# Edge-count build for the counts path of the first network: one-hot layout, pairing of two node tiles in one matmul, bank layout and buffer placement

A Trainium2 kernel in raw Bass, reviewed for correctness before it was run.

## The reference

~~~python
import numpy as np
import jax
import jax.numpy as jnp
def _softmax(x, axis=-1):
    return jax.nn.softmax(x, axis=axis)
def _gelu(x):
    return jax.nn.gelu(x, approximate=True)
def _silu(x):
    return jax.nn.silu(x)
def _sigmoid(x):
    return jax.nn.sigmoid(x)
def _layernorm(x, axis=-1, eps=1e-05):
    m = jnp.mean(x, axis=axis, keepdims=True)
    v = jnp.var(x, axis=axis, keepdims=True)
    return (x - m) / jnp.sqrt(v + eps)
def _scatter_add(tgt, idx, src, axis=0):
    return tgt.at[idx].add(src)
def _segment_sum(src, seg, n):
    return jax.ops.segment_sum(src, seg, n)
kernel_name = 'mk_gnn_resnorm_d2_gnn_r32_8f750e'
def setup_inputs(seed: int=0):
    np.random.seed(seed)
    _w = jnp.asarray
    def _rec_inputs():
        import jax
        import jax.numpy as jnp
        _gk = jax.random.key(seed)
        x = -0.000202 + 1 * jax.random.normal(jax.random.fold_in(_gk, 1), (3125, 64), jnp.float32)
        _s = jax.random.randint(jax.random.fold_in(_gk, 2), (50000,), 0, 3125, jnp.int32)
        _d = jax.random.randint(jax.random.fold_in(_gk, 3), (50000,), 0, 3125, jnp.int32)
        _loop = jnp.arange(3125, dtype=jnp.int32)
        src = jnp.concatenate([_s, _d, _loop])
        dst = jnp.concatenate([_d, _s, _loop])
        _o = jnp.argsort(dst, stable=True)
        src = src[_o]
        dst = dst[_o]
        return (x, src, dst)
    x, src, dst = _rec_inputs()
    def _L0_gnn_setup():
        import jax, jax.numpy as jnp
        import numpy as np
        N_NODES = 3125
        N_EDGES = 50000
        D = 64
        N_LAYERS = 3
        def _sage_conv(x, src, dst, Wl, Wr, b, n_nodes):
            msgs = x[src]
            summed = jax.ops.segment_sum(msgs, dst, num_segments=n_nodes)
            cnt = jax.ops.segment_sum(jnp.ones(src.shape[0], x.dtype), dst, num_segments=n_nodes)
            agg = summed / jnp.maximum(cnt, 1.0)[:, None]
            return agg @ Wl + x @ Wr + b
        key = jax.random.key(seed)
        k1, k2, k3, k4 = jax.random.split(key, 4)
        x = jax.random.normal(k1, (N_NODES, D), dtype=jnp.float32)
        edge_index = jax.random.randint(k2, (2, N_EDGES), 0, N_NODES, dtype=jnp.int64)
        scale = 1.0 / np.sqrt(D)
        Wl = jax.random.normal(k3, (N_LAYERS, D, D), dtype=jnp.float32) * scale
        Wr = jax.random.normal(k4, (N_LAYERS, D, D), dtype=jnp.float32) * scale
        b = jnp.zeros((N_LAYERS, D), dtype=jnp.float32)
        return {'x': x, 'edge_index': edge_index, 'Wl': Wl, 'Wr': Wr, 'b': b}
    _L0_gnn_all = _L0_gnn_setup()
    _L0_gnn_in = {k: v for k, v in _L0_gnn_all.items() if k in ('Wl', 'Wr', 'b')}
    del _L0_gnn_all
    def _L1_gnn_setup():
        import jax, jax.numpy as jnp
        import numpy as np
        N, E, L, HEADS, HID = (50000, 18750, 4, 8, 128)
        IN_C, OUT_C = (64, 64)
        D_HEAD = HID // HEADS
        def _layer_norm(x, g, b, eps=1e-05):
            m = jnp.mean(x, axis=-1, keepdims=True)
            v = jnp.mean((x - m) ** 2, axis=-1, keepdims=True)
            return (x - m) * jax.lax.rsqrt(v + eps) * g + b
        def _transformer_conv(h, src, dst, Wq, bq, Wk, bk, Wv, bv, Ws, bs, Wbeta):
            n, f = h.shape
            q = (h @ Wq.T + bq)[dst].reshape(-1, HEADS, D_HEAD)
            k = (h @ Wk.T + bk)[src].reshape(-1, HEADS, D_HEAD)
            v = (h @ Wv.T + bv)[src].reshape(-1, HEADS, D_HEAD)
            alpha = jnp.sum(q * k, axis=-1) / float(np.sqrt(D_HEAD))
            amax = jax.ops.segment_max(alpha, dst, num_segments=n)
            ex = jnp.exp(alpha - amax[dst])
            denom = jax.ops.segment_sum(ex, dst, num_segments=n)
            a = ex / (denom[dst] + 1e-16)
            out = jax.ops.segment_sum((a[:, :, None] * v).reshape(-1, f), dst, num_segments=n)
            x_r = h @ Ws.T + bs
            beta = jax.nn.sigmoid(jnp.concatenate([out, x_r, out - x_r], axis=-1) @ Wbeta.T)
            return beta * x_r + (1.0 - beta) * out
        def _forward(x, src, dst, Wi, bi, Wq, bq, Wk, bk, Wv, bv, Ws, bs, Wbeta, ln_g, ln_b, W1, b1, W2, b2, Wo, bo):
            h = jax.nn.gelu(x @ Wi.T + bi, approximate=False)
            for i in range(L):
                res = h
                h = _transformer_conv(h, src, dst, Wq[i], bq[i], Wk[i], bk[i], Wv[i], bv[i], Ws[i], bs[i], Wbeta[i])
                h = _layer_norm(h + res, ln_g[i], ln_b[i])
                res = h
                f = jax.nn.gelu(h @ W1[i].T + b1[i], approximate=False) @ W2[i].T + b2[i]
                h = f + res
            return h @ Wo.T + bo
        key = jax.random.key(seed)
        ks = jax.random.split(key, 24)
        rn = lambda k, shp, s=0.05: jax.random.normal(k, shp, jnp.float32) * s
        x = jax.random.normal(ks[0], (N, IN_C), jnp.float32)
        edge_index = jax.random.randint(ks[1], (2, E), 0, N, dtype=jnp.int64)
        return {'x': x, 'edge_index': edge_index, 'Wi': rn(ks[2], (HID, IN_C)), 'bi': jnp.zeros((HID,), jnp.float32), 'Wq': rn(ks[3], (L, HID, HID)), 'bq': jnp.zeros((L, HID), jnp.float32), 'Wk': rn(ks[4], (L, HID, HID)), 'bk': jnp.zeros((L, HID), jnp.float32), 'Wv': rn(ks[5], (L, HID, HID)), 'bv': jnp.zeros((L, HID), jnp.float32), 'Ws': rn(ks[6], (L, HID, HID)), 'bs': jnp.zeros((L, HID), jnp.float32), 'Wbeta': rn(ks[7], (L, 1, 3 * HID)), 'ln_g': jnp.ones((L, HID), jnp.float32), 'ln_b': jnp.zeros((L, HID), jnp.float32), 'W1': rn(ks[8], (L, 4 * HID, HID)), 'b1': jnp.zeros((L, 4 * HID), jnp.float32), 'W2': rn(ks[9], (L, HID, 4 * HID)), 'b2': jnp.zeros((L, HID), jnp.float32), 'Wo': rn(ks[10], (OUT_C, HID)), 'bo': jnp.zeros((OUT_C,), jnp.float32)}
    _L1_gnn_all = _L1_gnn_setup()
    _L1_gnn_in = {k: v for k, v in _L1_gnn_all.items() if k in ('Wi', 'bi', 'Wq', 'bq', 'Wk', 'bk', 'Wv', 'bv', 'Ws', 'bs', 'Wbeta', 'ln_g', 'ln_b', 'W1', 'b1', 'W2', 'b2', 'Wo', 'bo')}
    del _L1_gnn_all
    return {'x': x, 'src': src, 'dst': dst, 'L0_gnn_Wl': _L0_gnn_in['Wl'], 'L0_gnn_Wr': _L0_gnn_in['Wr'], 'L0_gnn_b': _L0_gnn_in['b'], 'L1_gnn_Wi': _L1_gnn_in['Wi'], 'L1_gnn_bi': _L1_gnn_in['bi'], 'L1_gnn_Wq': _L1_gnn_in['Wq'], 'L1_gnn_bq': _L1_gnn_in['bq'], 'L1_gnn_Wk': _L1_gnn_in['Wk'], 'L1_gnn_bk': _L1_gnn_in['bk'], 'L1_gnn_Wv': _L1_gnn_in['Wv'], 'L1_gnn_bv': _L1_gnn_in['bv'], 'L1_gnn_Ws': _L1_gnn_in['Ws'], 'L1_gnn_bs': _L1_gnn_in['bs'], 'L1_gnn_Wbeta': _L1_gnn_in['Wbeta'], 'L1_gnn_ln_g': _L1_gnn_in['ln_g'], 'L1_gnn_ln_b': _L1_gnn_in['ln_b'], 'L1_gnn_W1': _L1_gnn_in['W1'], 'L1_gnn_b1': _L1_gnn_in['b1'], 'L1_gnn_W2': _L1_gnn_in['W2'], 'L1_gnn_b2': _L1_gnn_in['b2'], 'L1_gnn_Wo': _L1_gnn_in['Wo'], 'L1_gnn_bo': _L1_gnn_in['bo']}
def reference(x, src, dst, L0_gnn_Wl, L0_gnn_Wr, L0_gnn_b, L1_gnn_Wi, L1_gnn_bi, L1_gnn_Wq, L1_gnn_bq, L1_gnn_Wk, L1_gnn_bk, L1_gnn_Wv, L1_gnn_bv, L1_gnn_Ws, L1_gnn_bs, L1_gnn_Wbeta, L1_gnn_ln_g, L1_gnn_ln_b, L1_gnn_W1, L1_gnn_b1, L1_gnn_W2, L1_gnn_b2, L1_gnn_Wo, L1_gnn_bo):
    import jax
    import jax.numpy as jnp
    def _L0_gnn_ref(x, edge_index, Wl, Wr, b):
        import jax, jax.numpy as jnp
        import numpy as np
        N_NODES = 3125
        N_EDGES = 50000
        D = 64
        N_LAYERS = 3
        def _sage_conv(x, src, dst, Wl, Wr, b, n_nodes):
            msgs = x[src]
            summed = jax.ops.segment_sum(msgs, dst, num_segments=n_nodes)
            cnt = jax.ops.segment_sum(jnp.ones(src.shape[0], x.dtype), dst, num_segments=n_nodes)
            agg = summed / jnp.maximum(cnt, 1.0)[:, None]
            return agg @ Wl + x @ Wr + b
        src, dst = (edge_index[0], edge_index[1])
        n = x.shape[0]
        h = x
        for i in range(N_LAYERS - 1):
            h = _sage_conv(h, src, dst, Wl[i], Wr[i], b[i], n)
            h = jax.nn.relu(h)
        h = _sage_conv(h, src, dst, Wl[-1], Wr[-1], b[-1], n)
        return h
    def _L1_gnn_ref(x, edge_index, Wi, bi, Wq, bq, Wk, bk, Wv, bv, Ws, bs, Wbeta, ln_g, ln_b, W1, b1, W2, b2, Wo, bo):
        import jax, jax.numpy as jnp
        import numpy as np
        N, E, L, HEADS, HID = (50000, 18750, 4, 8, 128)
        IN_C, OUT_C = (64, 64)
        D_HEAD = HID // HEADS
        def _layer_norm(x, g, b, eps=1e-05):
            m = jnp.mean(x, axis=-1, keepdims=True)
            v = jnp.mean((x - m) ** 2, axis=-1, keepdims=True)
            return (x - m) * jax.lax.rsqrt(v + eps) * g + b
        def _transformer_conv(h, src, dst, Wq, bq, Wk, bk, Wv, bv, Ws, bs, Wbeta):
            n, f = h.shape
            q = (h @ Wq.T + bq)[dst].reshape(-1, HEADS, D_HEAD)
            k = (h @ Wk.T + bk)[src].reshape(-1, HEADS, D_HEAD)
            v = (h @ Wv.T + bv)[src].reshape(-1, HEADS, D_HEAD)
            alpha = jnp.sum(q * k, axis=-1) / float(np.sqrt(D_HEAD))
            amax = jax.ops.segment_max(alpha, dst, num_segments=n)
            ex = jnp.exp(alpha - amax[dst])
            denom = jax.ops.segment_sum(ex, dst, num_segments=n)
            a = ex / (denom[dst] + 1e-16)
            out = jax.ops.segment_sum((a[:, :, None] * v).reshape(-1, f), dst, num_segments=n)
            x_r = h @ Ws.T + bs
            beta = jax.nn.sigmoid(jnp.concatenate([out, x_r, out - x_r], axis=-1) @ Wbeta.T)
            return beta * x_r + (1.0 - beta) * out
        def _forward(x, src, dst, Wi, bi, Wq, bq, Wk, bk, Wv, bv, Ws, bs, Wbeta, ln_g, ln_b, W1, b1, W2, b2, Wo, bo):
            h = jax.nn.gelu(x @ Wi.T + bi, approximate=False)
            for i in range(L):
                res = h
                h = _transformer_conv(h, src, dst, Wq[i], bq[i], Wk[i], bk[i], Wv[i], bv[i], Ws[i], bs[i], Wbeta[i])
                h = _layer_norm(h + res, ln_g[i], ln_b[i])
                res = h
                f = jax.nn.gelu(h @ W1[i].T + b1[i], approximate=False) @ W2[i].T + b2[i]
                h = f + res
            return h @ Wo.T + bo
        src, dst = (edge_index[0], edge_index[1])
        return _forward(x, src, dst, Wi, bi, Wq, bq, Wk, bk, Wv, bv, Ws, bs, Wbeta, ln_g, ln_b, W1, b1, W2, b2, Wo, bo)
    edge_index = jnp.stack([src, dst])
    x = _layernorm(x + _L0_gnn_ref(x, edge_index, L0_gnn_Wl, L0_gnn_Wr, L0_gnn_b), axis=-1)
    x = _layernorm(x + _L1_gnn_ref(x, edge_index, L1_gnn_Wi, L1_gnn_bi, L1_gnn_Wq, L1_gnn_bq, L1_gnn_Wk, L1_gnn_bk, L1_gnn_Wv, L1_gnn_bv, L1_gnn_Ws, L1_gnn_bs, L1_gnn_Wbeta, L1_gnn_ln_g, L1_gnn_ln_b, L1_gnn_W1, L1_gnn_b1, L1_gnn_W2, L1_gnn_b2, L1_gnn_Wo, L1_gnn_bo), axis=-1)
    return x
_drawn_inputs = setup_inputs
def setup_inputs(seed=0):
    import zlib
    import numpy as np
    out = dict(_drawn_inputs(seed))
    spreads = {'L0_gnn_b': (0.0, 0.1),
     'L1_gnn_bi': (0.0, 0.1),
     'L1_gnn_bq': (0.0, 0.8),
     'L1_gnn_bk': (0.0, 0.8),
     'L1_gnn_bv': (0.0, 0.1),
     'L1_gnn_bs': (0.0, 0.1),
     'L1_gnn_ln_g': (1.0, 0.2),
     'L1_gnn_ln_b': (0.0, 0.1),
     'L1_gnn_b1': (0.0, 0.1),
     'L1_gnn_b2': (0.0, 0.1),
     'L1_gnn_bo': (0.0, 0.1)}
    factors = {'L1_gnn_Wk': 2.859}
    for name, (base, spread) in spreads.items():
        noise = np.random.default_rng([zlib.crc32(name.encode()), seed]).standard_normal(out[name].shape)
        drawn = base * np.exp(spread * noise) if base else spread * noise
        out[name] = jnp.asarray(drawn.astype(out[name].dtype))
    for name, factor in factors.items():
        out[name] = (out[name] * factor).astype(out[name].dtype)
    return out
~~~

## The kernel before

This version passed the check below.

Parts that the change does not touch are left out, as marked.

~~~python
from contextlib import ExitStack
import concourse.bass as bass
from concourse import mybir
ALU = mybir.AluOpType
ACT = mybir.ActivationFunctionType
AX = mybir.AxisListType
F32 = mybir.dt.float32
BF16 = mybir.dt.bfloat16
I32 = mybir.dt.int32
P = 128
def build(nc, t_in, out):
    N, D = t_in["x"].shape
    E = t_in["src"].shape[0]
    HID = t_in["wqkvs"].shape[1]
    LS, LT = t_in["wlr"].shape[0], t_in["wqkvs"].shape[0]
    FF = t_in["w1t"].shape[2]
    HEADS = 8
    DH = HID // HEADS
    VW = DH + 1
    KV = HID + HEADS * VW
    FC = FF // P
    T = -(-N // P)
    NP = T * P
    LAST = N - (T - 1) * P
    DUMMY = NP
    CH = 8
    CH_LOG = 3
    NB = 4
    GMAX = 2 * T + E // CH + NB
    EJ = -(-E // P)
    EL = E - (P - 1) * EJ
    JB = next(j for j in range(32, 0, -1) if EJ % (2 * j) == 0)
    HN = -(-N // 64)
    DEG_CLAMP = 4095.0
    NEG = -1.0e30
    ZW = 512
    Z_STORES = 16 * (3 + -(-((E + CH) // ZW) // P))
    G = next(g for g in (5, 4, 3, 2, 1) if T % g == 0)
    LAG = G + 2
    RESULTS = ((0, T - G), (T - G, T))
    SS = 64
    SC = SS // CH
    LO = 32
    HI = NP // LO
    PAIRS = -(-T // 2)
    Q = 32
    W_LOADS = 16 * (2 + LT + 2 + 1 + 6 + 2)
    ctx = ExitStack()
    with ctx:
        def sb(name, shape, dt=F32):
            return ctx.enter_context(nc.sbuf_tensor(name, shape, dt))
        def ps(name):
            return ctx.enter_context(nc.psum_tensor(name, [P, 512], F32))
        def sem(name):
            return ctx.enter_context(nc.semaphore(name))
        def dram(name, shape, dt=F32):
            return nc.dram_tensor(name, shape, dt, kind="Internal").ap()
        src_run = dram("src_run", (2 * E + CH + P,), I32)
        natural = dram("natural", (3, 64 * 64))
        posrec = dram("posrec", (NP, 4), I32)
        slot_ids = dram("slot_ids", (GMAX + NB, P, CH), I32)
        xtab = dram("xtab", (NP + 1, D))
        kvtab = dram("kvtab", (NP + 1, KV))
        counts = dram("counts", (2 * PAIRS, HI, P * LO), BF16)
        diff_i = sb("diff_i", [P, P], I32)
        ident = sb("ident", [P, P])
        upper = sb("upper", [P, P])
        iota64_i = sb("iota64_i", [P, P], I32)
        iota64 = sb("iota64", [P, P], BF16)
        iota8 = sb("iota8", [P, CH])
        node_i = sb("node_i", [P, T], I32)
        nodekey_i = sb("nodekey_i", [64, 64], I32)
        nodekey = sb("nodekey", [64, 64])
        zeros = sb("zeros", [P, ZW])
# ... lines 75 to 82 left out
        meta_i = sb("meta_i", [1, 4], I32)
        pool_a = sb("pool_a", [P, NB * CH * KV])
        pool_b = sb("pool_b", [P, T * KV])
        dst_i = pool_b[:, 0:EJ].bitcast(I32)
        dhi_i = pool_b[:, EJ:2 * EJ].bitcast(I32)
# ... lines 88 to 90 left out
        src_i = pool_b[:, 5 * EJ:6 * EJ].bitcast(I32)
        s_a, s_b, s_m, s_n = (pool_a[:, P * i:P * i + P] for i in range(4))
        s_at, s_bt = (pool_a[0:64, P * i:P * i + P] for i in (4, 5))
        s_next = pool_a[0:64, 6 * P:6 * P + 64]
        s_before = pool_a[:, 7 * P:8 * P]
# ... lines 96 to 167 left out
        rstd = sb("rstd", [P, T])
        h1 = sb("h1", [P, G, HID])
        hs = sb("hs", [P, G, HID])
        turned_work = sb("turned_work", [P, 2 * G * P + 2 * FC * P])
        h1T = turned_work[:, 0:G * P]
        hT = turned_work[:, G * P:2 * G * P]
        gT = turned_work[:, 2 * G * P:].rearrange("p (u c k) -> p u c k", u=2, c=FC)
        triw = sb("triw", [P, G, 3 * HID])
        NC = G
        free_a = arena[:, :, :, :].rearrange("p a t d -> p (a t d)")
        def half(base, at, n):
            return base[:, at:at + n // 2].bitcast(BF16)
        cw = P * LO // 2
        in_a = 3 * T * HID // cw
        where = [(free_a, i * cw) for i in range(in_a)] + [(pool_a, 5 * LO * D // 2 + i * cw) for i in range(NC - in_a)]
        cnt = [half(space, at, P * LO)[0:HI, :].rearrange("a (d b) -> a d b", b=LO) for space, at in where[:NC]]
        xnat = pool_a[0:HI, 0:LO * D].rearrange("a (b f) -> a b f", b=LO)
        x3 = half(pool_a, LO * D, LO * 3 * D)[0:HI, :].rearrange("a (b c f) -> a b c f", b=LO, c=3)
        slot_f = pool_a[:, 0:T * SS].rearrange("p (t s) -> p t s", s=SS)
        slot_v = pool_a[:, T * SS:2 * T * SS].rearrange("p (t s) -> p t s", s=SS)
        raw64 = pool_a[:, 2 * T * SS:3 * T * SS].bitcast(I32).rearrange("p (t s) -> p t s", s=SS)
        slot_i = pool_a[:, 3 * T * SS:4 * T * SS].bitcast(I32).rearrange("p (t s) -> p t s", s=SS)
        a_at = 0
        halves = free_a[:, a_at:a_at + 2 * 2 * PAIRS * SS].rearrange("p (c t s) -> p c t s", c=2, s=SS)
        a_at += 2 * 2 * PAIRS * SS
        halvesT = half(free_a, a_at, PAIRS * 2 * P).rearrange("p (k c d) -> p k c d", k=PAIRS, c=2)
        a_at += PAIRS * P
        hots = []
        for _ in range(2):
            hots.append((half(free_a, a_at, Q * HI).rearrange("p (d a) -> p d a", a=HI),
                         half(free_a, a_at + Q * HI // 2, Q * LO).rearrange("p (d b) -> p d b", b=LO)))
            a_at += Q * (HI + LO) // 2
        assert a_at <= 3 * T * HID
        SL = (T * SS + (NB - 1) * CH)
        slot_list = pool_b[:, T * D:T * D + SL].bitcast(I32)
        cq = half(pool_b, T * D + SL, 4 * Q * LO)[0:HI, :].rearrange("a (v c f) -> a v c f", v=2, c=2)
        psum = [ps(f"psum{i}") for i in range(8)]
        p_hist, p_t, p_y = psum[0:3]
        p_big = [psum[4 + (2 if i == G - 1 else i % 2)] for i in range(G)]
        p_turn = psum[0:2]
        p_wide = psum[2:4]
        p_f2 = psum[4:6]
        p_acc = psum[6]
        p_t2 = psum[7]
        names = """const_pool const_dve dst_free dst_ld src_ld zero_st hot_ready hot_used hist_done pre_ready pre_done
            nat_ready nat_st nat_ld nat_ldb nat_turned rec_ready rec_st pos_ld deg_ready degT_done cnt_ready base_done
            meta_ready run_ready raw_in ids_ready ids_stored xgath x_ready x_st w_ld catp catt catc mm_done out_ready
            out_st past_wait ones_ready b1_done b1_used w1_ld kv_ready kv_st d_ready e_done z_ready z_done var_ready
            std_done h1_ready h1_turned h1T_ready f1_done g_done f2_done hs_ready hs_turned hT_ready proj_done
            x1_ready x1_turned xT_ready hi_done hi_ready fvar_ready fstd_done w_ready sum_done acc_saved raw64_ld
            lists_ready lists_st halves_ready halves_turned halvesT_ready hot2_ready hot2_used next_ld src_i_ld
            disorder_ready s_hot s_turned s_copied s_product s_placed s_stored cq_ready xnat_ld x3_ready big_done""".split()
        S = {n: sem(n) for n in names}
        raw_ld = [sem(f"raw_ld{u}") for u in range(NB)]
        ids_st = [sem(f"ids_st{u}") for u in range(NB)]
        SG, TR = [([sem(f"{w}_ids_ld{u}") for u in range(NB)], [sem(f"{w}_rows_ld{u}") for u in range(NB)],
                   sem(f"{w}_chunk_done"), sem(f"{w}_gathered")) for w in ("sage", "tran")]
        cq_st = [sem(f"cq_st{v}") for v in range(2)]
        cnt_ld = [sem(f"cnt_ld{i}") for i in range(NC)]
        def base(eng, t):
# ... lines 228 to 244 left out
        def _(sp):
# ... lines 246 to 259 left out
            for r in range(0, rows, P):
                m = min(P, rows - r)
                sp.dma_start(src_run[E + r * ZW:E + (r + m) * ZW].rearrange("(p j) -> p j", j=ZW), zi[0:m, :]).then_inc(S["zero_st"], 16)
            sp.dma_start(src_run[E + rows * ZW:2 * E + CH].rearrange("(p j) -> p j", p=1), zi[0:1, 0:n_tail - rows * ZW]).then_inc(S["zero_st"], 16)
            sp.dma_start(xtab[N:NP + 1, :], zeros[0:NP + 1 - N, 0:D]).then_inc(S["zero_st"], 16)
            sp.dma_start(kvtab[DUMMY:DUMMY + 1, :], zeros[0:1, 0:KV]).then_inc(S["zero_st"], 16)
            sp.dma_start(wlr[:, :, :], t_in["wlr"].rearrange("l k n -> k l n")).then_inc(S["w_ld"], 16)
            sp.dma_start(wqkvs[:, 0:LT, :], t_in["wqkvs"].rearrange("l k n -> k l n")).then_inc(S["w_ld"], 16)
# ... lines 268 to 289 left out
            total = chunk_total(sp)
            def feed(sems, layers, before=None, halves=False):
                ids_ld, rows_ld, chunk_done, gathered = sems
                sp.sem_inc(chunk_done, NB)
# ... lines 294 to 334 left out
            def lists_and_counts():
                sp.wait_ge(S["lists_ready"], 1)
                with sp.Fori(0, T) as t:
                    lo = base(sp, t)
                    with sp.Fori(lo, base(sp, t + 1)) as g:
                        at = (t * SS + (g - lo) * CH).with_bounds(min_val=0, max_val=SL - CH)
                        sp.dma_start(slot_ids[bass.ds(g, 1), :, :].rearrange("a p s -> (a p) s"), slot_list[:, bass.ds(at, CH)]).then_inc(S["lists_st"], 16)
                with sp.Fori(0, PAIRS) as k:
                    for v in range(4):
                        wait_count(sp, S["cq_ready"], 4 * k + (v + 3))
                        sp.dma_start(counts[bass.ds(2 * k, 2), :, v * Q * LO:(v + 1) * Q * LO].rearrange("c a f -> a c f"), cq[:, v % 2, :, :]).then_inc(cq_st[v % 2], 16)
                for v in range(2):
                    sp.wait_ge(cq_st[v], 16 * 2 * PAIRS)
                wait_count(sp, S["lists_st"], total * 16)
            def counts_in():
                with sp.Fori(0, LS) as layer:
                    with sp.If(layer > 0):
                        wait_count(sp, S["x_st"], layer * (16 * T))
                        wait_count(sp, S["mm_done"], layer * T)
                    sp.dma_start(xnat.rearrange("a b f -> a (b f)"), xtab[0:NP, :].rearrange("(a b) f -> a (b f)", b=LO)).then_inc(S["xnat_ld"], 16)
                    load_counts(layer)
            def load_counts(layer):
# ... lines 357 to 374 left out
        def _(pool):
# ... lines 376 to 392 left out
            def run_by_chunk():
                with pool.Fori(0, total, NB) as g:
                    for u in range(NB):
                        wait_count(pool, S["run_ready"], g + (u + 1))
                        pool.indirect_dma_start(raw[:, u, :], None, runs,
                                                bass.IndirectOffsetOnAxis(ap=run_i[:, u, :], axis=0)).then_inc(raw_ld[u], 16)
            def gather_all_slots(sems, layer, table, rows):
                ids_ld, rows_ld = sems[0:2]
                with pool.Fori(0, total, NB) as g:
# ... lines 402 to 408 left out
            for reg in landed:
                pool.reg_mov(reg, 0)
            def gather(sems, layer, table, rows):
                ids_ld, rows_ld = sems[0:2]
                whole = whole_chunks(pool)
# ... lines 414 to 426 left out
            def all_read(sems, layer):
                for u in range(NB):
                    wait_count(pool, sems[1][u], 16 * CH * ((layer + 1) * total // NB))
            def store(table, rows, ready, stored, count):
                for t in range(T):
                    wait_count(pool, ready, count * T + (t + 1))
                    pool.indirect_dma_start(table, bass.IndirectOffsetOnAxis(ap=posn[:, t, 0:1], axis=0),
                                            rows[:, t, :], None).then_inc(stored, 16)
                wait_count(pool, stored, count * (16 * T) + 16 * T)
            with pool.If(disordered(pool) > 0):
# ... lines 437 to 468 left out
        def _(dve):
# ... lines 470 to 563 left out
            def mask_by_chunk():
                with dve.Fori(0, T) as t:
                    dve.drain()
                    nc.vector.tensor_copy(left[:, :], deg_pos[:, bass.ds(t, 1)])
                    with dve.Fori(base(dve, t), base(dve, t + 1)) as g:
# ... lines 569 to 577 left out
                        dve.drain()
                        nc.vector.tensor_scalar(ids_out[:, bass.ds(u, 1), :], rawf[:, :], float(DUMMY), None, ALU.add).then_inc(S["ids_ready"], 1)
            def sage_output(t, layer):
                wait_count(dve, S["mm_done"], layer * T + t + 1)
# ... lines 582 to 597 left out
                        dve.drain()
                        nc.vector.tensor_scalar(cat[:, 0:D], agg[:, :], inv_cnt[:, bass.ds(t, 1)], None, ALU.mult)
                        nc.vector.tensor_copy(cat[:, D:2 * D], xp[:, bass.ds(t, 1), :])
                        dve.drain().then_inc(S["catp"], 1)
                        sage_output(t, layer)
            def build_counts():
                dve.wait_ge(S["raw64_ld"], 16 * T)
                nc.vector.tensor_scalar(slot_f, raw64, 1.0, None, ALU.add)
                nc.vector.tensor_tensor(slot_v, iota64[:, 0:SS].unsqueeze(1).to_broadcast((P, T, SS)),
                                        deg_pos[:, :].unsqueeze(2).to_broadcast((P, T, SS)), ALU.is_lt)
                nc.vector.memset(slot_list[:, T * SS:SL], DUMMY)
                nc.vector.memset(halves[:, 0, T:2 * PAIRS, :], -1.0)
                nc.vector.memset(halves[:, 1, T:2 * PAIRS, :], -1.0)
                dve.drain()
                nc.vector.tensor_tensor(slot_f, slot_f, slot_v, ALU.mult)
                dve.drain()
                nc.vector.tensor_scalar(slot_v, slot_v, -float(DUMMY + 1), float(DUMMY), ALU.mult, ALU.add)
                nc.vector.tensor_scalar(slot_i, slot_f, -1.0, None, ALU.add)
                dve.drain()
                nc.vector.tensor_tensor(slot_list[:, 0:T * SS].rearrange("p (t s) -> p t s", s=SS), slot_f, slot_v, ALU.add)
                dve.drain().then_inc(S["lists_ready"], 1)
                nc.vector.tensor_scalar(raw64, slot_i, LO.bit_length() - 1, None, ALU.arith_shift_right)
                dve.drain()
                nc.vector.tensor_copy(halves[:, 0, 0:T, :], raw64)
                nc.vector.tensor_scalar(slot_i, slot_i, LO - 1, None, ALU.bitwise_and)
                dve.drain()
                nc.vector.tensor_copy(halves[:, 1, 0:T, :], slot_i)
                dve.drain().then_inc(S["halves_ready"], 1)
                dve.wait_ge(S["halvesT_ready"], PAIRS)
                with dve.Fori(0, PAIRS) as k:
                    for v in range(4):
                        wait_count(dve, S["hot2_used"], 4 * k + (v + 1))
                        for c, n in ((0, HI), (1, LO)):
                            ins = nc.vector.tensor_tensor(
                                hots[v % 2][c], iota64[:, 0:n].unsqueeze(1).to_broadcast((P, Q, n)),
                                halvesT[:, bass.ds(k, 1), c, v * Q:(v + 1) * Q].rearrange("p a d -> p (a d)").unsqueeze(2).to_broadcast((P, Q, n)),
                                ALU.is_equal)
                        ins.then_inc(S["hot2_ready"], 1)
            def sage_by_counts():
                with dve.Fori(0, LS) as layer:
                    wait_count(dve, S["xnat_ld"], 16 * layer + 16)
                    for c in range(3):
                        nc.vector.tensor_copy(x3[:, :, c, :], xnat)
                        dve.drain()
                        if c < 2:
                            nc.vector.tensor_tensor(xnat, xnat, x3[:, :, c, :], ALU.subtract)
                            dve.drain()
                    dve.drain().then_inc(S["x3_ready"], 1)
                    with dve.Fori(0, T // G) as j:
                        for i in range(G):
                            t = j * G + i
                            wait_count(dve, S["big_done"], layer * T + t + (NC + 1))
                            nc.vector.tensor_reduce(agg[:, :], p_big[i][:, 0:3 * D].rearrange("p (c f) -> p f c", c=3), AX.X, ALU.add)
                            dve.drain()
                            nc.vector.tensor_scalar(cat[:, 0:D], agg[:, :], inv_cnt[:, bass.ds(t, 1)], None, ALU.mult)
                            nc.vector.tensor_copy(cat[:, D:2 * D], xp[:, bass.ds(t, 1), :])
                            dve.drain().then_inc(S["catp"], 1)
                            sage_output(t, layer)
            def place_edges():
                nc.vector.tensor_copy(s_next, off_nat[:, :])
                nc.vector.tensor_scalar(s_before, diff_i[:, :], 0.0, None, ALU.is_lt)
                nc.vector.tensor_scalar(s_col[:, 4:5], diff_i[:, 0:1], -1.0, float(2 * E + CH), ALU.mult, ALU.add)
                with dve.Fori(0, EJ) as j:
                    at = bass.ds(j, 1)
                    dve.drain()
                    nc.vector.tensor_scalar(s_a[:, 0:64], iota64[:, 0:64], dhi[:, at], None, ALU.is_equal)
                    nc.vector.tensor_scalar(s_b[:, 0:64], iota64[:, 0:64], dlo[:, at], None, ALU.is_equal)
                    nc.vector.tensor_copy(s_src, src_i[:, at])
                    nc.vector.tensor_scalar(s_col[:, 2:3], dhi[:, at], 0.0, None, ALU.is_ge)
                    nc.vector.tensor_scalar(s_col[:, 3:4], dhi[:, at], 0.0, s_col[:, 4:5], ALU.is_lt, ALU.mult)
                    dve.drain().then_inc(S["s_hot"], 1)
                    wait_count(dve, S["s_turned"], j + 1)
                    nc.vector.tensor_copy(s_at, psum[1][0:64, 0:P])
                    nc.vector.tensor_copy(s_bt, psum[1][0:64, P:2 * P])
                    dve.drain().then_inc(S["s_copied"], 1)
                    wait_count(dve, S["s_product"], j + 1)
                    nc.vector.tensor_copy(s_n, psum[4][:, 0:P])
                    nc.vector.tensor_tensor(s_b[:, 64:128], psum[2][:, 0:64], s_b[:, 0:64], ALU.mult)
                    dve.drain()
                    nc.vector.tensor_tensor(s_m, psum[3][:, 0:P], s_n, ALU.mult)
                    nc.vector.tensor_reduce(s_col[:, 0:1], s_b[:, 64:128], AX.X, ALU.add)
                    dve.drain()
# ... lines 680 to 748 left out
            def scores(g, ql, layer):
# ... lines 750 to 761 left out
                nc.vector.tensor_tensor(delta[:, this, :, :].rearrange("p a h s -> p (a h) s"), score[:, this, :, :].rearrange("p a h s -> p (a h) s"),
                                        score[:, other, :, CH:CH + 1].rearrange("p a h s -> p (a h) s").to_broadcast((P, HEADS, CH + 1)), ALU.subtract).then_inc(S["d_ready"], 1)
            def weigh(g, ql, sums):
                u, v = g % NB, g % 2
# ... lines 766 to 883 left out
            for n, (lo, hi) in enumerate(RESULTS):
                wait_count(dve, S["kv_ready"], LT * T + hi)
                dve.drain()
                nc.vector.scalar_tensor_tensor(out=y_all[:, lo:hi, :], in0=q_all[:, lo:hi, 0:D], scalar=float(DH) ** 0.5, in1=x0[:, lo:hi, :],
                                               op0=ALU.mult, op1=ALU.add)
                dve.drain()
# ... lines 890 to 903 left out
        @block.scalar
        def _(act):
            act.wait_ge(S["meta_ready"], 1)
            def run_starts():
                act.sem_inc(S["ids_stored"], NB)
                with act.Fori(0, T) as t:
                    act.drain()
                    nc.scalar.activation(run_at[:, :], off_pos[:, bass.ds(t, 1)], ACT.Copy)
                    with act.Fori(base(act, t), base(act, t + 1)) as g:
                        wait_count(act, S["ids_stored"], g + 1)
                        act.drain()
                        nc.scalar.activation(run_i[:, bass.ds(g % NB, 1), :], run_at[:, :], ACT.Copy).then_inc(S["run_ready"], 1)
                        nc.scalar.activation(run_at[:, :], run_at[:, :], ACT.Copy, bias=float(CH))
            def counts_out():
                for k in range(PAIRS):
                    act.wait_ge(S["halves_turned"], k + 1)
                    nc.scalar.copy(halvesT[:, k, :, :].rearrange("p c d -> p (c d)"), psum[k % 2][:, 0:2 * P]).then_inc(S["halvesT_ready"], 1)
                act.sem_inc(S["cq_ready"], 2)
                with act.Fori(0, PAIRS) as k:
                    for v in range(4):
                        if v < 2:
                            with act.If(k > 0):
                                wait_count(act, cq_st[v], 32 * k)
                        else:
                            wait_count(act, cq_st[v - 2], 32 * k + 16)
                        wait_count(act, S["hot2_used"], 4 * k + (v + 3))
                        for b in range(4):
                            nc.scalar.copy(cq[:, v % 2, b // 2, b % 2 * 512:(b % 2 + 1) * 512], psum[4 * (v % 2) + b][0:HI, :])
                        act.drain().then_inc(S["cq_ready"], 1)
            def turned_cats():
                with act.Fori(0, LS * T) as n:
                    wait_count(act, S["catt"], n + 1)
                    nc.scalar.copy(catT[:, :], p_t[:, 0:P]).then_inc(S["catc"], 1)
            with act.If(base(act, 1) > SC):
                run_starts()
                turned_cats()
            with act.Else():
                counts_out()
                turned_cats()
            act.wait_ge(S["var_ready"], 1)
            nc.scalar.activation(std[:, :], std[:, :], ACT.Sqrt)
            act.drain().then_inc(S["std_done"], 1)
            def turned(i, src, dst, name_in, name_out, n):
                wait_count(act, S[name_in], n + 1)
                nc.scalar.copy(dst[:, i * P:(i + 1) * P], src[:, 0:P]).then_inc(S[name_out], 1)
            def projections(t, n, bank):
                wait_count(act, S["proj_done"], n + 1)
                ts = bass.ds(t, 1)
                p = p_wide[bank]
                nc.scalar.activation(q_all[:, ts, :], p[:, 0:HID], ACT.Copy, scale=float(DH) ** -0.5)
                nc.scalar.activation(kvn[:, ts, 0:HID], p[:, HID:2 * HID], ACT.Copy)
                nc.scalar.activation(kvn[:, ts, HID:KV].rearrange("p a (h w) -> p (a h) w", w=VW)[:, :, 0:DH],
                                     p[:, 2 * HID:3 * HID].rearrange("p (h w) -> p h w", w=DH), ACT.Copy)
                nc.scalar.activation(r_all[:, ts, :], p[:, 3 * HID:4 * HID], ACT.Copy)
                act.drain().then_inc(S["kv_ready"], 1)
# ... lines 959 to 985 left out
            def save_sum(i, ql, n):
                wait_count(act, S["sum_done"], ql + n + 2)
                nc.scalar.copy(acc[:, i, :], p_acc[:, 0:HEADS * VW]).then_inc(S["acc_saved"], 1)
                act.drain().then_inc(S["sum_done"], 1)
            def gate_exp(m):
# ... lines 991 to 997 left out
            def first_turned(j):
                for i in range(G):
                    wait_count(act, S["x1_turned"], j * G + (i + 1))
                    nc.scalar.copy(h1T[0:D, i * P:(i + 1) * P], p_turn[i % 2][0:D, 0:P]).then_inc(S["xT_ready"], 1)
            def first_gelu(j):
                wait_count(act, S["hi_ready"], j + 1)
# ... lines 1004 to 1066 left out
            result_deviations(1)
        @block.tensor
        def _(pe):
            pe.wait_ge(S["const_dve"], 2)
            zb = zeros[:, 0:32].bitcast(BF16)
            pe.sem_inc(S["hot_used"], 2)
            nc.tensor.matmul(p_hist[0:64, 0:64], zb, zb, start=True, stop=False)
            with pe.Fori(0, EJ // (2 * JB)) as i:
                for u in range(2):
                    wait_count(pe, S["hot_ready"], 2 * i + (u + 1))
                    for j in range(JB):
                        mm = nc.tensor.matmul(p_hist[0:HN, 0:64], hot_hi[u][:, 0:HN, j], hot_lo[u][:, :, j], start=False, stop=False)
                    mm.then_inc(S["hot_used"], 1)
            nc.tensor.matmul(p_hist[0:64, 0:64], zb, zb, start=False, stop=True).then_inc(S["hist_done"], 1)
            pe.wait_ge(S["pre_ready"], 1)
            nc.tensor.matmul(p_y[0:64, 0:1], upper[0:64, 0:64], rowsum[:, 0:1], start=True, stop=True).then_inc(S["pre_done"], 1)
            pe.wait_ge(S["nat_ld"], 48)
            for i in range(3):
                nc.tensor.transpose(p_t[:, i * T:(i + 1) * T], nat_row[:, i, :], ident[0:T, 0:T]).then_inc(S["nat_turned"], 1)
            pe.wait_ge(S["deg_ready"], 1)
            nc.tensor.transpose(p_t[0:T, 0:P], deg_pos[:, :], ident[:, :]).then_inc(S["degT_done"], 1)
            pe.wait_ge(S["cnt_ready"], 1)
            pe.wait_ge(S["disorder_ready"], 1)
            nc.tensor.matmul(p_y[0:1, 64:65], disorder[:, 0:1], disorder[:, 1:2], start=True, stop=True)
            nc.tensor.matmul(p_y[0:1, 0:T + 1], chunks_f[0:T, 1:2], upper[0:T, 0:T + 1], start=True, stop=True).then_inc(S["base_done"], 1)
            pe.wait_ge(S["w_ld"], W_LOADS)
            def turn_cat(n):
                wait_count(pe, S["catp"], n)
                nc.tensor.transpose(p_t[:, 0:P], cat[:, :], ident[:, :]).then_inc(S["catt"], 1)
            def times_weights(layer, n):
                wait_count(pe, S["catc"], n)
                nc.tensor.matmul(p_y[:, 0:D], catT[:, :], wlr[:, bass.ds(layer, 1), :], start=True, stop=True).then_inc(S["mm_done"], 1)
            def count_edges():
                pe.wait_ge(S["halves_ready"], 1)
                for k in range(PAIRS):
                    if k >= 2:
                        pe.wait_ge(S["halvesT_ready"], k - 1)
                    for c in range(2):
                        tr = nc.tensor.transpose(psum[k % 2][:, c * P:(c + 1) * P], halves[:, c, 2 * k:2 * k + 2, :].rearrange("p t s -> p (t s)"), ident[:, :])
                    tr.then_inc(S["halves_turned"], 1)
                pe.sem_inc(S["hot2_used"], 2)
                with pe.Fori(0, PAIRS) as k:
                    for v in range(4):
                        wait_count(pe, S["hot2_ready"], 4 * k + (v + 1))
                        wait_count(pe, S["cq_ready"], 4 * k + (v + 1))
                        for d in range(Q):
                            for c in range(2):
                                rows = slice(SS * c, SS * c + SS)
                                mm = nc.tensor.matmul(psum[4 * (v % 2) + 2 * c + d // 16][0:HI, d % 16 * LO:(d % 16 + 1) * LO],
                                                      hots[v % 2][0][rows, d, :], hots[v % 2][1][rows, d, :], start=True, stop=True)
                        mm.then_inc(S["hot2_used"], 1)
            def aggregate():
                pe.sem_inc(S["big_done"], NC)
                with pe.Fori(0, LS) as layer:
                    wait_count(pe, S["x3_ready"], layer + 1)
                    with pe.Fori(0, T // G) as j:
                        for i in range(G):
                            n = layer * T + j * G + i
                            wait_count(pe, cnt_ld[i], (layer * (T // G) + j) * 16 + 16)
                            for b in range(LO):
                                if b == LO * 3 // 4:
                                    if i:
                                        turn_cat(n)
                                    else:
                                        with pe.If(j > 0):
                                            turn_cat(n)
                                mm = nc.tensor.matmul(p_big[i][:, 0:3 * D], cnt[i][:, :, b], x3[:, b, :, :].rearrange("a c f -> a (c f)"),
                                                      start=(b == 0), stop=(b == LO - 1))
                            mm.then_inc(S["big_done"], 1)
                            if i:
                                times_weights(layer, n)
                            else:
                                with pe.If(j > 0):
                                    times_weights(layer, n)
                    turn_cat((layer + 1) * T)
                    times_weights(layer, (layer + 1) * T)
            pe.wait_ge(S["meta_ready"], 1)
            with pe.If(disordered(pe) > 0):
                with pe.Fori(0, EJ) as j:
                    wait_count(pe, S["s_hot"], j + 1)
                    nc.tensor.transpose(psum[1][0:64, 0:P], s_a[:, 0:64], ident[:, :])
                    nc.tensor.transpose(psum[1][0:64, P:2 * P], s_b[:, 0:64], ident[:, :]).then_inc(S["s_turned"], 1)
                    wait_count(pe, S["s_copied"], j + 1)
                    nc.tensor.matmul(psum[2][:, 0:64], s_at, s_next, start=True, stop=True)
                    nc.tensor.matmul(psum[3][:, 0:P], s_at, s_at, start=True, stop=True)
                    nc.tensor.matmul(psum[4][:, 0:P], s_bt, s_bt, start=True, stop=True)
                    nc.tensor.matmul(psum[5][0:64, 0:64], s_a[:, 0:64], s_b[:, 0:64], start=True, stop=True).then_inc(S["s_product"], 1)
            with pe.If(base(pe, 1) > SC):
                with pe.Fori(0, LS) as layer:
# ... lines 1156 to 1158 left out
            with pe.Else():
                count_edges()
                aggregate()
            nc.tensor.transpose(p_t2[:, 0:LT * FC], b1_row[:, :], ident[0:LT * FC, 0:LT * FC]).then_inc(S["b1_done"], 1)
            pe.wait_ge(S["ones_ready"], 1)
            pe.sem_inc(S["acc_saved"], 1)
            pe.sem_inc(S["sum_done"], 1)
            for name in ("h1_turned", "h1T_ready", "f1_done", "g_done", "f2_done"):
                pe.sem_inc(S[name], LAG)
            nc.tensor.matmul(p_acc[:, 0:HEADS * VW], ident[:, :], zeros[:, 0:HEADS * VW], start=True, stop=True).then_inc(S["sum_done"], 1)
            def turn(i, states, bank, name_in, count, name_out, rows=P):
                if count is not None:
                    wait_count(pe, S[name_in], count)
                nc.tensor.transpose(p_turn[bank][0:rows, 0:P], states[:, i, 0:rows], ident[:, :]).then_inc(S[name_out], 1)
            def project(i, layer, n, bank):
                wait_count(pe, S["hT_ready"], n + 1)
                nc.tensor.matmul(p_wide[bank][:, :], ones_row[:, :], bqkvs_row[:, bass.ds(layer, 1), :], start=True, stop=False)
                nc.tensor.matmul(p_wide[bank][:, :], hT[:, i * P:(i + 1) * P], wqkvs[:, bass.ds(layer, 1), :],
                                 start=False, stop=True).then_inc(S["proj_done"], 1)
            def project_all(layer, n):
                for i in range(G):
# ... lines 1180 to 1188 left out
            def inner(i, n, bank):
                wait_count(pe, S["h1T_ready"], n + 1)
                for c in range(FC):
                    mm = nc.tensor.matmul(p_wide[bank][:, c * P:(c + 1) * P], w1[:, c * P:(c + 1) * P], h1T[:, i * P:(i + 1) * P],
                                          start=True, stop=True)
                mm.then_inc(S["f1_done"], 1)
            def outer(i, layer, n):
                wait_count(pe, S["g_done"], n + 1)
                nc.tensor.matmul(column(i), ones_row[:, :], b2_row[:, bass.ds(layer, 1), :], start=True, stop=False)
                for c in range(FC):
                    mm = nc.tensor.matmul(column(i), gT[:, i % 2, c, :], w2[:, bass.ds(layer, 1), c, :], start=False, stop=(c == FC - 1))
                mm.then_inc(S["f2_done"], 1)
            def add_chunk(g, ql):
                wait_count(pe, S["w_ready"], ql + 1)
                for s in range(CH + 1):
                    mm = nc.tensor.matmul(p_acc[:, 0:HEADS * VW], ident[:, :], wv[:, bass.ds(g % 2, 1), s, :],
                                          start=(s == 0), stop=(s == CH))
                mm.then_inc(S["sum_done"], 1)
            def first_products(j):
                for i in range(G):
# ... lines 1209 to 1211 left out
                for i in range(G):
                    wait_count(pe, S["xT_ready"], j * G + (i + 1))
                    nc.tensor.matmul(column(i), h1T[0:D, i * P:(i + 1) * P], wi[:, :], start=True, stop=True).then_inc(S["hi_done"], 1)
            first_products(0)
            with pe.Fori(0, T // G - 1) as j:
# ... lines 1217 to 1271 left out
def kernel(**inputs):
# ... lines 1273 to 1293 left out
    for name, v in given.items():
        v = np.ascontiguousarray(v)
        arrays["in_" + name] = v
        t_in[name] = nc.dram_tensor("in_" + name, v.shape, mb.dt.from_np(v.dtype), kind="ExternalInput").ap()
    out = nc.dram_tensor("out_0", a["x"].shape, mb.dt.float32, kind="ExternalOutput").ap()
# ... lines 1299 to 1302 left out
~~~

## The change

The count matrices are built from one-hot matrices of the high and low parts of each source id. The change handles both node tiles of a pair in one 128-row matmul: the odd tile's low part is raised by `LO`, so its counts land in columns 32 to 63. This halves the matmuls in `count_edges`. The one-hots are laid out with the node innermost and compared against a prebuilt grid, so both Vector inputs are unit-stride bf16. The second one-hot buffer and the grid move into `pool_a`, which the slot arrays no longer fully need, and the Scalar copies unscramble the new bank order.

~~~diff
--- before.py
+++ after.py
@@ -43,8 +43,9 @@
     LO = 32
     HI = NP // LO
     PAIRS = -(-T // 2)
     Q = 32
+    DB = Q // 4
     W_LOADS = 16 * (2 + LT + 2 + 1 + 6 + 2)
     ctx = ExitStack()
     with ctx:
         def sb(name, shape, dt=F32):
@@ -191,14 +192,15 @@
         halves = free_a[:, a_at:a_at + 2 * 2 * PAIRS * SS].rearrange("p (c t s) -> p c t s", c=2, s=SS)
         a_at += 2 * 2 * PAIRS * SS
         halvesT = half(free_a, a_at, PAIRS * 2 * P).rearrange("p (k c d) -> p k c d", k=PAIRS, c=2)
         a_at += PAIRS * P
-        hots = []
-        for _ in range(2):
-            hots.append((half(free_a, a_at, Q * HI).rearrange("p (d a) -> p d a", a=HI),
-                         half(free_a, a_at + Q * HI // 2, Q * LO).rearrange("p (d b) -> p d b", b=LO)))
-            a_at += Q * (HI + LO) // 2
-        assert a_at <= 3 * T * HID
+        hot_w = Q * (HI + 2 * LO) // 2
+        hots = [(half(space, at, Q * HI).rearrange("p (a d) -> p a d", d=Q),
+                 half(space, at + Q * HI // 2, Q * 2 * LO).rearrange("p (b d) -> p b d", d=Q))
+                for space, at in ((free_a, a_at), (pool_a, 0))]
+        grid2 = half(pool_a, 4 * T * SS, HI * Q).rearrange("p (a d) -> p a d", d=Q)
+        assert a_at + hot_w <= 3 * T * HID and hot_w <= 2 * T * SS and 2 * LO <= HI
+        assert 4 * T * SS + HI * Q // 2 <= NB * CH * KV and 2 * SS == P
         SL = (T * SS + (NB - 1) * CH)
         slot_list = pool_b[:, T * D:T * D + SL].bitcast(I32)
         cq = half(pool_b, T * D + SL, 4 * Q * LO)[0:HI, :].rearrange("a (v c f) -> a v c f", v=2, c=2)
         psum = [ps(f"psum{i}") for i in range(8)]
@@ -621,17 +623,21 @@
                 nc.vector.tensor_copy(halves[:, 0, 0:T, :], raw64)
                 nc.vector.tensor_scalar(slot_i, slot_i, LO - 1, None, ALU.bitwise_and)
                 dve.drain()
                 nc.vector.tensor_copy(halves[:, 1, 0:T, :], slot_i)
+                dve.drain()
+                second = halves[:, 1, :, :].rearrange("p (k c) s -> p k c s", c=2)[:, :, 1, :]
+                nc.vector.tensor_scalar(second, second, float(LO), None, ALU.add)
+                nc.vector.tensor_copy(grid2, iota64[:, 0:HI].unsqueeze(2).to_broadcast((P, HI, Q)))
                 dve.drain().then_inc(S["halves_ready"], 1)
                 dve.wait_ge(S["halvesT_ready"], PAIRS)
                 with dve.Fori(0, PAIRS) as k:
                     for v in range(4):
                         wait_count(dve, S["hot2_used"], 4 * k + (v + 1))
-                        for c, n in ((0, HI), (1, LO)):
+                        for c, n in ((0, HI), (1, 2 * LO)):
                             ins = nc.vector.tensor_tensor(
-                                hots[v % 2][c], iota64[:, 0:n].unsqueeze(1).to_broadcast((P, Q, n)),
-                                halvesT[:, bass.ds(k, 1), c, v * Q:(v + 1) * Q].rearrange("p a d -> p (a d)").unsqueeze(2).to_broadcast((P, Q, n)),
+                                hots[v % 2][c], grid2[:, 0:n, :],
+                                halvesT[:, bass.ds(k, 1), c, v * Q:(v + 1) * Q].rearrange("p a d -> p (a d)").unsqueeze(1).to_broadcast((P, n, Q)),
                                 ALU.is_equal)
                         ins.then_inc(S["hot2_ready"], 1)
             def sage_by_counts():
                 with dve.Fori(0, LS) as layer:
@@ -927,9 +933,10 @@
                         else:
                             wait_count(act, cq_st[v - 2], 32 * k + 16)
                         wait_count(act, S["hot2_used"], 4 * k + (v + 3))
                         for b in range(4):
-                            nc.scalar.copy(cq[:, v % 2, b // 2, b % 2 * 512:(b % 2 + 1) * 512], psum[4 * (v % 2) + b][0:HI, :])
+                            nc.scalar.copy(cq[:, v % 2, :, b * DB * LO:(b + 1) * DB * LO].rearrange("a c (d l) -> a c d l", l=LO),
+                                           psum[4 * (v % 2) + b][0:HI, :].rearrange("a (d c l) -> a c d l", c=2, l=LO))
                         act.drain().then_inc(S["cq_ready"], 1)
             def turned_cats():
                 with act.Fori(0, LS * T) as n:
                     wait_count(act, S["catt"], n + 1)
@@ -1109,12 +1116,10 @@
                     for v in range(4):
                         wait_count(pe, S["hot2_ready"], 4 * k + (v + 1))
                         wait_count(pe, S["cq_ready"], 4 * k + (v + 1))
                         for d in range(Q):
-                            for c in range(2):
-                                rows = slice(SS * c, SS * c + SS)
-                                mm = nc.tensor.matmul(psum[4 * (v % 2) + 2 * c + d // 16][0:HI, d % 16 * LO:(d % 16 + 1) * LO],
-                                                      hots[v % 2][0][rows, d, :], hots[v % 2][1][rows, d, :], start=True, stop=True)
+                            mm = nc.tensor.matmul(psum[4 * (v % 2) + d // DB][0:HI, d % DB * 2 * LO:(d % DB + 1) * 2 * LO],
+                                                  hots[v % 2][0][:, :, d], hots[v % 2][1][:, :, d], start=True, stop=True)
                         mm.then_inc(S["hot2_used"], 1)
             def aggregate():
                 pe.sem_inc(S["big_done"], NC)
                 with pe.Fori(0, LS) as layer:
~~~

## The check

The check is the build for the chip, then a run in the instruction-level simulator with its race detector on. The run must end, and the outputs must be finite and agree with the reference within bounds. The ways it can end:

A. it passes
B. a data race: two accesses to the same memory (SBUF, PSUM or DRAM) that nothing orders, a PSUM bank conflict among them
C. a semaphore race: a wait that different increments can meet, or an increment or clear that is not ordered with a wait and can change what the wait sees
D. deadlock or hang: instructions wait on each other for ever, whether the build finds the cycle, the simulator stops, or the run times out
E. NaN or inf turns up in an output or on the way
F. wrong values: finite, but they differ from the reference by more than the check allows
G. a read of memory that was never written or still holds another tile's data, or an access out of bounds
H. the build refuses the kernel: no space, an operand or instruction that the hardware rules do not allow, or a check of the builder such as low-precision accumulation
I. the chip stops the program with an error

## The review, before the run

Sizes: T=25, NP=3200, LO=32, HI=100, PAIRS=13, SS=64, Q=32, DB=8, NB·CH·KV=8448, 3·T·HID=9600. Degrees are about 33 on average, so `base(1) > SC` should be false and the changed branch runs.

**Reuse of `pool_a`, the riskiest part.** `hots[1]` takes columns 0..2624, over `slot_f` (0..1600) and `slot_v` (1600..3200).
- Both are last read by the Vector engine when it writes `slot_list`. A drain and the `halvesT_ready` wait follow before the first `hots[1]` write, so this is safe.
- `grid2` takes 6400..8000, just past `slot_i` (4800..6400), and ends inside 8448.

Later writers of the same bytes are the `xnat` DMA (0..2048), `x3` (2048..5120) and `cnt[4]` (5120..7168).
- The DMAs follow `sp.wait_ge(cq_st[v], 16 * 2 * PAIRS)`.
- The chain behind that wait is last one-hot, `hot2_ready`, matmul, `hot2_used`, Scalar copy, `cq_ready`, store, `cq_st`. It covers the PE's last read of `hots[1]` and the Vector engine's last read of `grid2`.
- `x3` is written by the Vector engine after `xnat_ld`.

**`free_a`.** a_at is 3328+1664=4992 and hot_w is 2624, so `hots[0]` ends at 7616. The old pair ended at 9216, so no new bytes are touched. Every assert holds: 7616≤9600, 2624≤3200, 64≤100, 8000≤8448, 128=128.

**Semaphores.** No count changed. With n=4k+v:
- The Vector engine waits `hot2_used` ≥ n+1 with two credits, so group n-2 has released that buffer.
- The PE waits `cq_ready` ≥ n+1, so copy n-2 has emptied the four banks.
- The Scalar engine waits n+3, so group n has finished.
- The increment still sits on the last matmul and on the second one-hot instruction, as in the version that passed.

**PSUM.** Node d goes to bank 4·(v%2)+d//8, columns (d%8)·64..+64. Over 32 nodes this fills four whole banks on partitions 0..99, exactly what the copies read. Each matmul is its own start/stop group on disjoint columns. Clearing the bank's written bits, as the Trainium skill's "PSUM — Partial Sum Buffer" describes for a first matmul, leaves the data alone, and nothing accumulates between matmuls. Opposite parities of v use opposite bank sets.

**Pairing.** `halves[:, c, 2 * k:2 * k + 2, :]` transposes to rows 0..63 for tile 2k and 64..127 for tile 2k+1. `second` picks odd t through `(k c)` with c=1, after a drain, and is finished before `halves_ready`. Even-tile rows match only low values 0..31 and odd-tile rows only 32..63, so the halves do not mix.

**Padding.** An empty slot has high part -1, which matches nothing in 0..99. Its low part of 31 or 63 is multiplied by zero. Padding tile 25 is memset to -1 in both parts, and its low part becomes 31, also harmless. No unwritten element enters the 128-row contraction.

**Copy layout.** The bank order is (d c l). The destination `cq[:, v % 2, :, b * DB * LO:...]` is c, then (d l). Both sides have shape [100, 2, 8, 32], with three free dimensions. Column (8b+d)·32+l of half c is what the unchanged store expects.

**Values and operands.** Iota values up to 99, low values up to 63 and counts up to 64 are exact in bf16. The strided stationary and moving views `[:, :, d]` have a step of 32 elements, and the histogram already uses views of this kind. Broadcast shapes agree: `grid2[:, 0:n, :]` and the `unsqueeze(1)` operand are both (P, n, Q).

**Least trust.** `grid2` lies in a part of `pool_a` that the count build did not use before, and some views of that buffer are in lines left out. Early-phase users would have to be finished before the degrees exist, and the later K/V gathers come long after the Vector engine's last read of the grid. The four-dimensional Scalar copy is the second doubtful place, but it fits three free dimensions.

A 90%, B 3%, C 1%, D 1%, E 1%, F 2%, G 1%, H 1%, I 0%.

Forecast: A

## The result

The version passed the check.

## Which parts matter

Each of these was run through the same check:

- the change without its part at lines 625 to 625 (from `dve.drain().then_inc(S["halves_ready"], 1)`) of the kernel before: read memory that it had not written, or went out of bounds ("RuntimeError: Attempt to read data for sbuf tensor pool_a (id: 25) accessed memory that's partially uninitialized")
- the change without its part at lines 931 to 931 (from `nc.scalar.copy(cq[:, v % 2, b // 2, b % 2 * 512:(b % 2 + 1) * 512], ps`) of the kernel before: gave wrong values ("output 0 (3125, 64): relative error 1.514e-01 (under 2e-2 is asked for); farthest at (360, 59): -0.2876576781272888 for -1.5860291719436646")
- the change without its part at lines 1113 to 1116 (from `for c in range(2):`) of the kernel before: was refused by the build ("AssertionError: matmul output partition dimension mismatch: expected 32 (lhsT free dimension), but got 100 /   line 1306, in kernel: build(nc, t_in, out) /   line 1075, in build: @block.tensor")

## Why

Two of the three runs with a part left out also show that the counts branch really executes in this check: one run gave wrong outputs, and one stopped on a read of `pool_a`.

**The grid.** Both one-hots compare against `grid2`, at columns 6400 to 8000 of `pool_a`. It is filled by `nc.vector.tensor_copy(grid2, ...)`, and `dve.drain().then_inc(S["halves_ready"], 1)` stands before the first read. The run without the part at line 625 stopped with "accessed memory that's partially uninitialized" on `pool_a`. So no earlier phase wrote all of those bytes, and the fill is the only thing that makes the grid readable.

That part also holds the `+LO` step, so the run does not test `second` alone. By the code, without `float(LO)` both tiles would add into columns 0 to 31, and 32 to 63 would stay zero (not run).

**Pairing.** `second` picks the odd tiles after a drain. Even-tile rows hold low parts 0 to 31 and odd-tile rows 32 to 63, so one contraction over 128 rows keeps the two tiles in separate columns. Empty slots have high part -1 and contribute nothing. The padding tile is set to -1 in both parts, so all 128 rows are written; the raise makes its low part 31 instead of 32 to 63, and its high part of -1 still matches nothing.

**Matmul indexing.** The one-hots are now (a d) and (b d), so the node must be the last index: `hots[v % 2][0][:, :, d]`. With the old matmul the build said "expected 32 (lhsT free dimension), but got 100". The old `[rows, d, :]` picks one high value and leaves 32 nodes. The output has HI=100 partitions, so the shapes could not agree.

**Bank order.** Each bank now holds eight nodes of both tiles in (d c l) order, where it used to hold sixteen nodes of one tile. The new copy reads that order and writes c first, which the unchanged store to `counts` expects. With the old copy the element counts still agree, so nothing is refused, and the run gave "relative error 1.514e-01". Bank 1, for example, would go to half 0 at columns 512 to 1023, the place of nodes 16 to 31 of the even tile's group.

**Buffer reuse.** `hots[1]` covers columns 0 to 2624, over `slot_f` and part of `slot_v`. The last read of those is the write of `slot_list`. A drain and `dve.wait_ge(S["halvesT_ready"], PAIRS)` come before the first one-hot.

At the other end, `xnat` and `x3` overwrite these columns, and `cnt[4]` (5120 to 7168) overwrites part of `grid2`. The loads come after `sp.wait_ge(cq_st[v], 16 * 2 * PAIRS)`, and `x3` follows `xnat_ld`. Each store lies behind its copy, its matmuls and its one-hots.

**Counts.** There are 13 pairs of four groups, so n runs from 0 to 51.
- With two credits, Vector's wait `hot2_used` ≥ n+1 means group n-2 has finished.
- The PE's `cq_ready` ≥ n+1 means copy n-2 has finished.
- Scalar's `hot2_used` ≥ n+3 means group n has finished.

An increment of `hot2_used` on each matmul would break the first and the third (not run).

**Not settled.** No run leaves out the new placement of `hots`, the new compare, or `second` by itself. For those, only the code and the pass of the whole version speak.

## On a chip

The pass says nothing about speed. Both matmul operands now step 32 bf16 elements, 64 bytes, between reads, where the old slices were contiguous; the Trainium skill's "SBUF — State Buffer" says each access that crosses to a new 16-byte line pays a penalty. Whether half as many matmuls and unit-stride Vector inputs outweigh that is shown by nothing here.

## The review in hindsight

The forecast was right. Three steps decided it. The first followed `hots[1]` from the last old reader of its columns, and both new `pool_a` ranges to their next writers. The second worked out the 128-row contraction with empty slots and the padding tile included. The third matched the bank order (d c l) against the copy and the store.

The runs bear out the third directly: the new copy is needed for right values. They also show that the grid's fill is needed, because its bytes were not all written before.

The review named `grid2` as the least trusted place, because earlier users of that stretch of `pool_a` are in lines left out. The run without the fill shows only that the stretch had not been fully written before. That the whole version passed with the race detector on closes the rest of the doubt for this check.

One gap is small. The review relates the later `xnat`, `x3` and `cnt[4]` to the moved buffers but does not repeat the argument for `cnt[0]` to `cnt[3]`. Of those, `cnt[2]` and `cnt[3]` overlap `hots[0]` in `free_a`, and the same `cq_st` wait covers them.

## What to carry to other kernels

When a change reorders results inside PSUM banks, write the column order out on the producing and the consuming side. Here the old copy still had a legal shape, and only the output values showed the mismatch. A swapped index order in a matmul operand was caught by the build because the two sizes, 32 and 100, differ. When a new constant table is laid in a shared buffer, find the instruction that fills all of it and the drain or semaphore before its first read.
